# A change to a kernel

A Trainium2 kernel in raw Bass. Each change is traced through the code before it is run; then its result is given, and at the end why.

## The inputs

The reference program's inputs, by name, type and shape:

~~~text
x: float32 [8, 256, 256]
ctx_1024: float32 [8, 120, 256]
mask_1x1xSxS2_ik0: int32 [1, 1, 256, 120]
L0_xattn_w_q: float32 [256, 256]
L0_xattn_w_k: float32 [256, 256]
L0_xattn_w_v: float32 [256, 256]
L0_xattn_w_o: float32 [256, 256]
L0_ffn_gate_w: float32 [256, 64]
L0_ffn_shared_gate_w: float32 [256, 1]
L0_ffn_shared_gate_up_w: float32 [256, 1024]
L0_ffn_shared_down_w: float32 [512, 256]
L0_ffn_expert_gate_up_w: float32 [64, 256, 256]
L0_ffn_expert_down_w: float32 [64, 128, 256]
L1_xattn_W_q: float32 [256, 256]
L1_xattn_b_q: float32 [256]
L1_xattn_W_k: float32 [256, 256]
L1_xattn_b_k: float32 [256]
L1_xattn_W_v: float32 [256, 256]
L1_xattn_b_v: float32 [256]
L1_xattn_W_o: float32 [256, 256]
L1_xattn_b_o: float32 [256]
L1_ffn_gate_weight: float32 [32, 256]
L1_ffn_gate_bias: float32 [32]
L1_ffn_w_gate: float32 [32, 256, 128]
L1_ffn_w_up: float32 [32, 256, 128]
L1_ffn_w_down: float32 [32, 128, 256]
L1_ffn_shared_w_gate: float32 [256, 128]
L1_ffn_shared_w_up: float32 [256, 128]
L1_ffn_shared_w_down: float32 [128, 256]
L1_ffn_anchor_w_gate: float32 [16, 256, 64]
L1_ffn_anchor_w_up: float32 [16, 256, 64]
L1_ffn_anchor_w_down: float32 [16, 64, 256]
~~~

## The kernel

This version passes the check below. Parts that the changes do not touch are left out, as marked.

~~~python
import numpy as np
import concourse.bass as bass
from concourse import mybir
from contextlib import ExitStack
F32 = mybir.dt.float32
I32 = mybir.dt.int32
U32 = mybir.dt.uint32
ALU = mybir.AluOpType
ACT = mybir.ActivationFunctionType
AX = mybir.AxisListType
P = 128
D = 256
NT = 16
NB = 8
SK = 120
H = 16
ROW = 280
E0 = 64
CAP = 128
R1 = 32
NA = 16
E1 = R1 + NA
T1 = 128
# ... lines 24 to 26 left out
NEW = 22
EARLY = 3
BIG = 65536.0
SEG = 17
DUM = R1 * SEG
SEG_A = DUM + 1
DUM_A = SEG_A + NA * SEG
BIG1 = 131072.0
OFF = 30000.0
# ... lines 36 to 41 stand in the diff
def constants():
    p = np.arange(P, dtype=np.float32)[:, None]
    j = np.arange(P, dtype=np.float32)[None, :]
    t = np.arange(NT, dtype=np.float32)[None, :, None] * P + p[:, :, None]
    k = np.arange(8, dtype=np.float32)[None, None, :]
    parts = [
        ("ident", (p == j)),
        ("upper", (p < j)),
        ("ones", np.ones((P, P))),
        ("d0", (t * K0 + k - OFF).reshape(P, -1)),
# ... lines 52 to 54 left out
        ("step", np.broadcast_to(np.where(j == 0, -1, P * j)[:, :16], (P, 16))),
        ("nb1", np.broadcast_to(BIG1 - P * (SEG * j + (j >= R1))[:, :E1], (P, E1))),
        ("part", p),
        ("pad", np.full((P, 8), NEG)),
        ("side", np.concatenate([p % 32 < 16, p % 32 >= 16], 1)),
        ("pair", np.broadcast_to((j[:, :64] < 16) | (j[:, :64] >= 48), (P, 64))),
    ]
    at, place, cols = 0, {}, []
    for name, a in parts:
        place[name] = (at, a.shape[1])
# ... lines 65 to 70 stand in the diff
    def wait_ge(self, name, n):
        if n > self.had.get(name, 0):
            self.engine.wait_ge(self.sems[name], n)
            self.had[name] = n
# ... lines 75 to 77 left out
    def up(self):
        self.n += 1
        return self.sem, 1
WNAMES = ["wq0", "wk0", "wv0", "wo0", "wq1", "wk1", "wv1", "wo1"]
SIGNALS = (
    ["l_c", "l_ct", "l_mask", "l_wr0", "l_s0", "l_small", "out"]
    + [f"l_x{i}" for i in range(4)] + ["l_" + n for n in WNAMES]
# ... lines 85 to 98 stand in the diff
    place = constants()[1]
    ncst = sum(n for _, n in place.values())
    buf0 = nc.dram_tensor("buf0", [E0 * P, ROW], F32)
    buf1 = nc.dram_tensor("buf1", [(DUM_A + 1) * P, ROW], F32)
    yb0 = nc.dram_tensor("yb0", [2048 * K0, D], F32)
    yb1 = nc.dram_tensor("yb1", [2048 * 6, D], F32)
    yba = nc.dram_tensor("yba", [2048, D], F32)
    x_d = a["x"].rearrange("b s d -> (b s) d").rearrange("(n p) d -> p n d", p=P)
    out_d = out.rearrange("b s d -> (b s) d").rearrange("(n p) d -> p n d", p=P)
    with ExitStack() as ctx:
        def sb(name, shape, dt=F32):
            return ctx.enter_context(nc.sbuf_tensor(name, shape, dt))
        PS = ctx.enter_context(nc.psum_tensor("PS", [P, 8, 512], F32))
        C = sb("C", [P, ncst])
        def cst(name):
            o, n = place[name]
            return C[:, o:o + n]
# ... lines 116 to 128 left out
        TE = sb("TE", [P, NTL])
        TI = sb("TI", [P, NTL], I32)
# ... lines 131 to 145 left out
        SUM = sb("SUM", [P, 2, 64])
# ... lines 147 to 156 left out
        Z = sb("Z", [P, ROW])
        TU = sb("TU", [P, NTL], I32)
        PAD = sb("PAD", [P, E1], I32)
        TOT = sb("TOT", [P, E1])
# ... lines 161 to 165 left out
        R = sb("R", [P, NR])
# ... lines 167 to 191 left out
        SM = reg(3 * 960).rearrange("p (s h k) -> p s h k", s=3, h=8)
# ... lines 193 to 198 left out
        SEL = reg(256).rearrange("p (s e) -> p s e", s=4)
# ... lines 200 to 207 left out
        EWR = [R[:, o:o + 768] for o in ring_at]
# ... lines 209 to 211 left out
        W1 = R[:, 0:24576].rearrange("p (e n) -> p e n", e=R1)
        WA = R[:, 24576:28672].rearrange("p (l n) -> p l n", l=NA)
        WD = R[0:64, 28672:32768].rearrange("p (l n) -> p l n", l=NA)
        YF = R[:, 0:NT * 1536].rearrange("p (s n) -> p s n", s=NT)
        YA = R[:, 24576:24576 + NT * D].rearrange("p (s n) -> p s n", s=NT)
        CM3 = SG0R[:, 0:E1 * 16].rearrange("p (e j) -> p e j", j=16)
        PADF = SG0R[:, E1 * 16:E1 * 17]
        sg1 = WS1[:, 0:256].rearrange("p (c n) -> p c n", c=2)
        su1 = WS1[:, 256:512].rearrange("p (c n) -> p c n", c=2)
# ... lines 221 to 226 stand in the diff
        def chunks(name):
            return a[name].rearrange("(c p) n -> p c n", p=P)
# ... lines 229 to 233 left out
        def misc(*key):
            return PS[:, spot[key], 0:256]
# ... lines 236 to 241 left out
        def tr2(e, out_, src):
            e.transpose(out_[:, 0:128], src[:, 0:128], ident)
            return e.transpose(out_[:, 128:256], src[:, 128:256], ident)
        def pause(n):
            for _ in range(n):
                yield
        def step(active):
            for g in list(active):
# ... lines 250 to 256 stand in the diff
                w.wait_ge(f"sc{s}", (n // 6 + 1) * 128 if l == 0 else (3 if s < 4 else 2) * 128 + (n // 6 + 1) * 112)
        def waits_x(w, l, n):
            if l == 0:
                w.wait_ge(f"l_x{n // 4}", 16)
            elif n in (0, 2):
                w.wait_ge("d_xc", n // 2 + 1)
            else:
                w.wait_ge("p_xc", 1 if n == 1 else n - 1)
        def sweep(l, main, prepare, finish, first, behind, each=None):
# ... lines 266 to 283 left out
        def _(e):
            w = Once(e, S)
            def attention(l, behind, ready):
# ... lines 287 to 299 left out
                if l:
                    w.wait_ge("d_xt", E0)
                    w.wait_ge("d_ac", E0)
# ... lines 303 to 384 left out
                def finish(n, active):
# ... lines 386 to 393 left out
                    mm(e, bank("wo", n, sem="d_x", n=16 * l + n + 1), pairs).then_inc(S["s_wo"], 1)
                    yield from pause(16)
                    w.wait_ge("d_hr", 16 * l + n + 1)
                    tr2(e, bank("h2t", n, sem="a_h2t", n=16 * l + n + 1), HR[:, n % 6, 0:D]).then_inc(S["s_h2t"], 1)
# ... lines 398 to 404 left out
                        yield from pause(18)
                    else:
# ... lines 407 to 413 stand in the diff
                        w.wait_ge("d_sum", 17 + n)
                    elif n:
                        w.wait_ge("d_sum", n)
# ... lines 417 to 419 left out
                    mm(e, m[:, 0:wd], [(upper, SEL[:, s, 0:wd]), (ones, SUM[:, k, 0:wd])]).then_inc(S["s_ps"], 1)
                    done.add(n)
                def main(u, slot):
# ... lines 423 to 425 left out
                    elif slot == 2 and 0 <= v < NU:
                        turn(v, 0)
                    elif slot == 3:
# ... lines 429 to 431 left out
                            scores(u + 1)
                done = set()
# ... lines 434 to 440 stand in the diff
                    yield from pause(8)
                    w.wait_ge("d_cnt", 4)
                    bank("tab", sem="d_tab", n=1)
                    m = PS[:, spot[1, "tab"], :]
                    for o, col in ((0, 3), (NTL, 2)):
                        e.matmul(m[:, o:o + T1], CNT[:, col:col + 1].broadcast_to([P, P]), ident, start=True, stop=True)
                        x = e.matmul(m[:, o + T1:o + NTL], CNT[:, col + 4:col + 5].broadcast_to([P, P]), ident[:, 0:TA],
# ... lines 448 to 450 left out
            def shared(l, nchunk, gate, up, down, ready, groups):
                k = nchunk * groups[0]
                for g in groups:
# ... lines 454 to 468 left out
                    for i in range(nchunk):
                        ws = k % 2
                        if k > 1:
                            w.wait_ge("d_as", 16 * l + k - 1)
# ... lines 473 to 476 left out
                    for j in range(4):
                        n, bk = 4 * g + j, (4, 6)[j % 2]
                        w.wait_ge("d_as", 16 * l + k)
                        if n > 1:
                            w.wait_ge("d_add", 16 * l + n - 1)
                        mm(e, PS[:, bk, 0:256],
                           [(AS_[:, (z0 + i) % 4, j * P:j * P + P], down(i)) for i in range(nchunk)]).then_inc(S["s_dn"], 1)
# ... lines 484 to 488 left out
            def turn_rows(i):
                j = i if i < E0 else i - E0
                w.wait_ge(f"bx{j % 4}", 16 * ((0 if i < E0 else 16) + j // 4 + 1))
                if j > 1:
                    w.wait_ge("d_xt", i - 1)
                tr2(e, PS[:, j % 2, 0:256], BX[:, j % 4, 0:D]).then_inc(S["s_ta"], 1)
            w.wait_ge("d_as", 4 * EARLY)
            w.wait_ge("d_add", 4 * EARLY)
            w.wait_ge("d_lg", 16)
            w.wait_ge("d_ps", 16)
            for i in range(E0 + 3):
                if i < E0:
                    turn_rows(i)
                if 0 <= i - 1 < E0:
# ... lines 503 to 509 stand in the diff
                        x = mm(e, PS[:, 2 + j % 2, o * P:o * P + P],
                               [(EWR[s][:, k * 256 + o * P:k * 256 + o * P + P], XT[:, j % 3, k, :]) for k in range(2)])
                    x.then_inc(S["s_g"], 1)
                if 0 <= i - 3 < E0:
                    j = i - 3
                    w.wait_ge("d_ac", j + 1)
                    if j > 1:
                        w.wait_ge("a_yt", j - 1)
                    e.matmul(PS[:, 4 + j % 2, 0:256], AC[:, j % 3, :], EWR[j % NEW][:, 512:768], start=True, stop=True).then_inc(
                        S["s_y"], 1)
            w.wait_ge("d_xt", E0)
            w.wait_ge("d_ac", E0)
# ... lines 522 to 530 left out
            w.wait_ge("d_add", 32)
            w.wait_ge("d_as", 20)
            w.wait_ge("a_sco", 16)
            w.wait_ge("d_cx", 32)
# ... lines 535 to 553 stand in the diff
                                     start=(k == 0), stop=(k == 1))
                    x.then_inc(S["s_g"], 1)
                if 0 <= i - 2 < NTL:
                    j, wd = i - 2, width(i - 2)
                    w.wait_ge("d_ac", E0 + j + 1)
                    if j > 1:
                        w.wait_ge("a_at", j - 1)
                    e.transpose(PS[0:wd, 6 + j % 2, 0:P], AC[:, j % 2, 0:wd], ident).then_inc(S["s_t2"], 1)
                if 0 <= i - 3 < NTL:
                    j, wd = i - 3, width(i - 3)
# ... lines 564 to 570 stand in the diff
        def _(e):
            w = Once(e, S)
            def w_load(i):
                dst, src, sem = (AW1 if i > 3 else AW0)[:, i % 4, :, :], chunks(WNAMES[i]), S["l_" + WNAMES[i]]
                if i % 4 < 3:
                    e.dma_start(dst, src).then_inc(sem, 16)
                else:
                    e.dma_start(dst[:, 0, :], src[:, 0, :]).then_inc(sem, 16)
                    e.dma_start(dst[0:64, 1, :], src[64:P, 1, :]).then_inc(sem, 16)
                    e.dma_start(dst[64:P, 1, :], src[0:64, 1, :]).then_inc(sem, 16)
            def x_load(i):
                e.dma_start(X[:, 4 * i:4 * i + 4, :], x_d[:, 4 * i:4 * i + 4, :]).then_inc(S[f"l_x{i}"], 16)
            e.dma_start(C[:, :], a["cst"]).then_inc(S["l_c"], 16)
# ... lines 584 to 596 left out
            for dst, src in (
                    (BV, a["bv"].partition_broadcast(P)), (BO[:, :], a["bo"].unsqueeze(0)), (BQK[:, :], a["bqk"]),
                    (GB[:, :], a["gbias"].partition_broadcast(P)), (WR1[:, :, :], chunks("gate1")),
                    (sg1, chunks("sg1")), (su1, chunks("su1")), (sd1, a["sd1"])):
# ... lines 601 to 611 stand in the diff
                    w.wait_ge("s_s", 64)
                    w.wait_ge("s_o", 32)
# ... lines 614 to 622 stand in the diff
                if i >= 4:
                    w.wait_ge("s_ta", i - 3)
                    w.wait_ge("d_wc", i - 3)
                e.dma_start(BX[:, i % 4, :], buf0[i * P:i * P + P, :]).then_inc(S[f"bx{i % 4}"], 16)
            for i in range(NT - 6, NT):
# ... lines 628 to 640 left out
            def yl_loads():
                for s in range(3):
                    w.wait_ge(f"yt{s}", 16 * ((E0 - s + 2) // 3))
# ... lines 644 to 651 left out
                waits_x(w, 1, NT - 1)
                w.wait_ge("s_v", 16)
                for g in range(2):
                    w1_load(g)
            yl_loads()
            w.wait_ge("s_wo", 32)
            w.wait_ge("s_o", 64)
            w.wait_ge("s_s", 128)
            for g in range(2, 6):
                w1_load(g)
            def pad(x):
# ... lines 663 to 684 stand in the diff
                else:
                    w.wait_ge("s_ta", E0)
                    w.wait_ge("d_wc", E0)
                e.dma_start(BX[:, i % 4, :], buf1t[bass.ds(r, 1), :, :].rearrange("a p r -> (a p) r")).then_inc(
# ... lines 689 to 698 stand in the diff
                if i < 8:
# ... lines 700 to 711 stand in the diff
                w.wait_ge(f"yt{s}", 16 * ((E0 + NTL - s + 2) // 3))
            for g in range(4):
                e.dma_start(YA[:, 4 * g:4 * g + 4, :], yva[:, 4 * g:4 * g + 4, :]).then_inc(S[f"ya{g}"], 16)
        @block.gpsimd
        def _(e):
            w = Once(e, S)
            e.memset(Z[:, :], 0.0).then_inc(S["p_z"], 1)
            e.memset(VAR, 0.0).then_inc(S["p_va"], 1)
            e.memset(SUM[:, :, :], 0.0).then_inc(S["p_set"], 1)
            e.memset(R8[:, :, :, :], NEG).then_inc(S["p_set"], 1)
            e.memset(GS[:, :, :], NEG).then_inc(S["p_set"], 1)
            def scatter(l, n):
                w.wait_ge("d_ri", 16 * l + n + 1)
# ... lines 725 to 727 left out
                for k in range(K1 if l else K0):
                    keep_pace(l)
                    e.indirect_dma_start(
# ... lines 731 to 733 left out
                        bounds_check=((DUM_A + 1) if l else E0) * P - 1, oob_is_err=False).then_inc(S[f"sc{n % 6}"], 16)
# ... lines 735 to 738 left out
            def keep_pace(l):
                u, slot = at_now
                if 0 <= u < NU:
                    if l == 0:
                        w.wait_ge(("d_cap", "d_cap", "d_mx", "d_mx", "a_ex", "a_ex")[slot], 2 * u + (1, 2, 1, 2, 2, 2)[slot])
                    else:
# ... lines 745 to 751 stand in the diff
                yield
            sweep(0, main, nothing, finish_of(0), None, [])
            def put_back(i, yb, bound):
                w.wait_ge("a_yt", i + 1)
                w.wait_ge("d_di", i + 1)
                j = i if i < E0 else i - E0
                e.indirect_dma_start(
                    out=yb[:, :], out_offset=bass.IndirectOffsetOnAxis(ap=DI[:, j:j + 1].bitcast(U32), axis=0),
                    in_=YT[:, i % 3, :], in_offset=None, bounds_check=bound, oob_is_err=False).then_inc(S[f"yt{i % 3}"], 16)
# ... lines 761 to 763 left out
            def y_add():
                for n in range(NT):
                    if n not in (0, 2):
# ... lines 767 to 769 left out
                        for wd in (512, 256):
                            w.wait_ge("p_y", py.n)
                            e.tensor_tensor(yl[:, 0:wd], yl[:, 0:wd], yl[:, wd:2 * wd], ALU.add).then_inc(*py.up())
                        w.wait_ge("p_y", py.n)
                        w.wait_ge("d_add", 16 if n >= 4 * EARLY else 4 * EARLY)
                        e.tensor_tensor(X[:, n, :], X[:, n, :], yl[:, 0:256], ALU.add).then_inc(S["p_xc"], 1)
                    yield from pause(7)
# ... lines 777 to 783 stand in the diff
            w = Once(e, S)
# ... lines 785 to 787 left out
            for u in (DUM, DUM_A):
                e.dma_start(buf1[u * P:u * P + P, :], Z[:, :]).then_inc(S["z_dum"], 16)
            b0f = buf0.rearrange("a b -> (a b)").rearrange("(p r n) -> p r n", p=P, n=ROW)
            y0f = yb0.rearrange("a b -> (a b)").rearrange("(p r n) -> p r n", p=P, n=D)
            places = [(b0f, r) for r in range(0, 64, 8)] + [(y0f, r) for r in range(0, 128, 8)]
            cleared = [0]
            def clear_one():
                if cleared[0] < len(places):
                    flat, r0 = places[cleared[0]]
                    cleared[0] += 1
                    wd = flat.shape[2]
                    e.dma_start(flat[:, r0:r0 + 8, :], Z[:, 0:wd].unsqueeze(1).broadcast_to([P, 8, wd])).then_inc(
                        S["z_b0" if cleared[0] <= 8 else "z_y0"], 16)
            def attention(l, each, behind, ready):
                for half in range(2):
                    w.wait_ge("s_kt", 4 * l + half + 1)
                    src = PS[:, half, 0:480].rearrange("p (b k) -> p b k", b=4)
                    for side in range(2):
                        dst = KALL[:, 0, 4 * half:4 * half + 4, side, :]
                        if l == 0:
                            w.wait_ge("l_c", 16)
                            e.activation(dst, src, ACT.Copy, scale=cst("side")[:, side:side + 1]).then_inc(S["a_kt"], 1)
                        else:
                            w.wait_ge("d_bq", 2)
                            e.activation(dst, src, ACT.Identity, bias=BKM[:, side:side + 1],
                                         scale=cst("side")[:, side:side + 1]).then_inc(S["a_kt"], 1)
# ... lines 814 to 818 left out
                def prepare(b):
# ... lines 820 to 824 left out
                    for i in range(2):
# ... lines 826 to 828 left out
                        e.copy(HT[:, s, :, i * P:i * P + P], two(misc(l, "ht", 2 * b + i))).then_inc(S["a_ht"], 1)
# ... lines 830 to 842 left out
                def exps(u, half):
                    z = u % 3
                    src = SM[:, z, 4 * half:4 * half + 4, :] if l == 0 else ps_scores(u, half)
# ... lines 846 to 911 left out
            def shared(l, nchunk, ready, groups):
                k = nchunk * groups[0]
                for g in groups:
                    while any(4 * g + j not in ready for j in range(4)):
                        yield
                    for i in range(nchunk):
# ... lines 918 to 920 left out
                        if k > 1:
                            w.wait_ge("d_as", (0, 16)[l] + k - 1)
# ... lines 923 to 930 left out
            def yt_out(i):
                j = i if i < E0 else i - E0
                w.wait_ge("s_y", i + 1)
                w.wait_ge("d_wc", i + 1)
                if i > 2:
                    w.wait_ge(f"yt{i % 3}", 16 * (i // 3))
                e.activation(YT[:, i % 3, :], PS[:, 4 + j % 2, 0:256], ACT.Copy, scale=WC[:, j % 8:j % 8 + 1]).then_inc(
                    S["a_yt"], 1)
            for i in range(E0 + 3):
                if 0 <= i - 1 < E0:
                    j = i - 1
                    w.wait_ge("s_g", j + 1)
                    if j > 1:
                        w.wait_ge("d_ac", j - 1)
# ... lines 945 to 951 left out
            attention(1, None, [shared(1, 1, ready1, range(4))], ready1)
# ... lines 953 to 983 stand in the diff
                    if j > 1:
                        w.wait_ge("d_ac", E0 + j - 1)
                    e.activation(SL[:, j % 2, 0:wd], PS[:, 2 + j % 2, 0:wd], ACT.Silu).then_inc(S["a_sl"], 1)
                if 0 <= i - 2 < NTL:
                    j, wd = i - 2, width(i - 2)
                    w.wait_ge("s_t2", j + 1)
                    if j > 1:
                        w.wait_ge("s_y", E0 + j - 1)
                    e.copy(AT[0:wd, j % 2, :], PS[0:wd, 6 + j % 2, 0:P]).then_inc(S["a_at"], 1)
# ... lines 993 to 999 left out
        def _(e):
# ... lines 1001 to 1010 left out
            def attention(l, route, rows, first, behind, ready, xc):
                for half in range(2):
                    w.wait_ge("s_kt", 4 * l + half + 3)
                    src = PS[:, 2 + half, 0:480].rearrange("p (b k) -> p b k", b=4)
                    for side in range(2):
                        dst, keep = KALL[:, 1, 4 * half:4 * half + 4, side, :], cst("side")[:, side:side + 1]
                        if l == 0:
                            e.tensor_scalar(dst, src, keep, None, ALU.mult).then_inc(S["d_kt"], 1)
                        else:
                            e.tensor_scalar(dst, src, BQK[:, 3:4], keep, ALU.add, ALU.mult).then_inc(S["d_kt"], 1)
# ... lines 1021 to 1089 left out
                def divide(n):
# ... lines 1091 to 1093 left out
                    if n > 1:
                        w.wait_ge("s_wo", 16 * l + n - 1)
                    e.tensor_tensor(CXT[:, s, :, :], two(PS[:, 6, 0:256]), two(RCT[:, s, :]), ALU.mult).then_inc(S["d_cx"], 1)
                def finish(n, active):
                    gs = 2 + n % 2
                    yield from pause(5)
                    w.wait_ge("s_wo", 16 * l + n + 1)
                    e.tensor_tensor(X[:, n, :], misc(l, "wo", n), X[:, n, :], ALU.add).then_inc(S["d_x"], 1)
# ... lines 1102 to 1106 left out
                    e.tensor_scalar(HR[:, n % 6, 0:D], X[:, n, :], MV[:, gs, 0, 0:1], NW[:, gs, 1, 0:1],
                                    ALU.subtract, ALU.mult).then_inc(S["d_hr"], 1)
                    yield from pause(8)
# ... lines 1110 to 1116 stand in the diff
                    if slot == 0 and here:
                        cap(u, 0) if l == 0 else highest(u, 0)
                    elif slot == 1 and here and l == 0:
                        cap(u, 1)
                    elif slot == 2 and here:
                        highest(u, 0 if l == 0 else 1)
                    elif slot == 3 and here and l == 0:
                        highest(u, 1)
                    elif slot == 4:
# ... lines 1126 to 1130 left out
            def shared(l, nchunk, ready, add, groups):
                k = nchunk * groups[0]
                for g in groups:
                    while any(4 * g + j not in ready for j in range(4)):
                        yield
                    for i in range(nchunk):
# ... lines 1137 to 1142 left out
                        e.tensor_tensor(AS_[:, z, :], SS_[:, ws, :], PS[:, 2 * ws + 1, :], ALU.mult).then_inc(S["d_as"], 1)
# ... lines 1144 to 1171 left out
                e.tensor_tensor(SEL[:, s, :], RP[:, s, :], LG[:, s, :], ALU.not_equal).then_inc(S["d_sel"], 1)
# ... lines 1173 to 1196 left out
                e.tensor_tensor(SUM[:, 1 - k, :], SUM[:, k, :], SEL[:, s, :], ALU.add).then_inc(S["d_sum"], 1)
# ... lines 1198 to 1207 left out
                e.tensor_scalar(RI[:, n % 6, :], K8[:, s, :], -1.0, BIG, ALU.mult, ALU.add).then_inc(S["d_ri"], 1)
# ... lines 1209 to 1217 left out
            e.tensor_scalar(BQK[:, 0:2], BQK[:, 0:2], 0.25, None, ALU.mult).then_inc(S["d_bq"], 1)
# ... lines 1219 to 1221 left out
            def matches(i, scalar):
                j = i if i < E0 else i - E0
                ids, dd, ww = (BX[:, j % 4, o:o + 8] for o in (256, 264, 272))
                e.scalar_tensor_tensor(out=JK[:, j % 2, 0, :], in0=ids, scalar=scalar, in1=dd, op0=ALU.is_equal, op1=ALU.mult,
                                       accum_out=DF[:, j % 4:j % 4 + 1]).then_inc(*dv.up())
                t = dv.n
                if j > 7:
                    w.wait_ge("a_yt", i - 7)
                e.scalar_tensor_tensor(out=JK[:, j % 2, 1, :], in0=ids, scalar=scalar, in1=ww, op0=ALU.is_equal, op1=ALU.mult,
                                       accum_out=WC[:, j % 8:j % 8 + 1]).then_inc(S["d_wc"], 1)
                w.wait_ge("dv", t)
                e.tensor_scalar(DI[:, j:j + 1], DF[:, j % 4:j % 4 + 1], OFF, None, ALU.add).then_inc(S["d_di"], 1)
# ... lines 1234 to 1238 left out
                e.tensor_copy(XT[:, j % 3, :, :], two(PS[:, j % 2, 0:256])).then_inc(S["d_xt"], 1)
# ... lines 1240 to 1251 left out
                    e.tensor_tensor(AC[:, j % 3, :], SL[:, j % 2, :], PS[:, 2 + j % 2, P:2 * P], ALU.mult).then_inc(S["d_ac"], 1)
# ... lines 1253 to 1265 left out
                        e.tensor_tensor(X[:, n, :], X[:, n, :], yl[:, 0:256], ALU.add).then_inc(S["d_xc"], 1)
                    xc.add(n)
                    yield from pause(7)
            def route1(n):
# ... lines 1270 to 1274 left out
                e.tensor_copy(mk[:, R1:40], cst("pad")[:, 0:8]).then_inc(*dv.up())
# ... lines 1276 to 1343 left out
                e.tensor_tensor(SEL[:, s, 0:R1], RP[:, s, 16:16 + R1], mk[:, 0:R1], ALU.not_equal).then_inc(*dv.up())
# ... lines 1345 to 1349 left out
                e.tensor_tensor(eq, idf[:, 0:6].unsqueeze(2).broadcast_to([P, 6, R1]),
                                cst("iota")[:, 0:R1].unsqueeze(1).broadcast_to([P, 6, R1]), ALU.is_equal).then_inc(*dv.up())
                t = dv.n
                yield
                w.wait_ge("dv", tc2)
# ... lines 1355 to 1360 stand in the diff
                yield
                w.wait_ge("dv", t)
# ... lines 1363 to 1376 left out
                e.reciprocal(SC1[:, s, 2:3], SC1[:, s, 1:2]).then_inc(*dv.up())
                t = dv.n
# ... lines 1379 to 1392 stand in the diff
                t = dv.n
                yield
                w.wait_ge("dv", t)
                e.max(K8[:, s, :], KEY[:, s, 0:E1]).then_inc(*dv.up())
# ... lines 1397 to 1399 left out
                e.tensor_scalar(RI[:, n % 6, :], K8[:, s, :], -1.0, BIG1, ALU.mult, ALU.add).then_inc(S["d_ri"], 1)
                pos_done.add(n)
            def add1(n, bank):
                e.tensor_tensor(X[:, n, :], PS[:, bank, 0:256], X[:, n, :], ALU.add).then_inc(S["d_add"], 1)
# ... lines 1404 to 1418 stand in the diff
                w.wait_ge("dv", dv.n)
                e.tensor_reduce(TIL[:, :], CM3, AX.X, ALU.add).then_inc(*dv.up())
                yield
                w.wait_ge("dv", dv.n)
                two_ = ((slice(0, R1), R1 - 1, 0, DUM), (slice(R1, E1), NA - 1, SEG_A, DUM_A))
                for es, top, lowest, dummy in two_:
                    e.tensor_tensor_scan(CUM[:, es], ones[:, 0:es.stop - es.start], TIL[:, es], 0.0, ALU.mult, ALU.add).then_inc(
# ... lines 1426 to 1428 left out
                w.wait_ge("d_pad", 1)
                part = cst("part")
                for i, (es, top, lowest, dummy) in enumerate(two_):
                    c = CNT[:, 4 * i:4 * i + 4]
                    e.tensor_scalar(CMP[:, es], CUM[:, es], part, 0.0, ALU.is_le, ALU.add, accum_out=c[:, 0:1]).then_inc(*dv.up())
# ... lines 1434 to 1437 left out
                for i, (es, top, lowest, dummy) in enumerate(two_):
                    c = CNT[:, 4 * i:4 * i + 4]
                    e.tensor_scalar(c[:, 2:3], c[:, 0:1], float(SEG), c[:, 1:2], ALU.mult, ALU.subtract).then_inc(*dv.up())
# ... lines 1441 to 1443 left out
                    e.tensor_scalar(c[:, 2:3], c[:, 2:3], float(dummy), None, ALU.min).then_inc(S["d_cnt"], 1)
                    e.tensor_scalar(c[:, 3:4], c[:, 0:1], float(top), None, ALU.min).then_inc(S["d_cnt"], 1)
# ... lines 1446 to 1448 left out
                e.tensor_copy(TI[:, :], m[:, 0:NTL]).then_inc(*dv.up())
                e.tensor_copy(TE[:, 0:T1], m[:, 0:T1]).then_inc(*dv.up())
                e.tensor_scalar(TE[:, T1:NTL], m[:, T1:NTL], float(R1), None, ALU.add).then_inc(*dv.up())
                e.tensor_copy(TU[:, :], m[:, NTL:2 * NTL]).then_inc(S["d_tab"], 1)
            combine = y_add()
            for _ in shared(0, 4, ready0, add0, range(EARLY, 4)):
                next(combine, None)
            ready1 = set()
# ... lines 1457 to 1463 stand in the diff
                w.wait_ge("d_add", 32)
                e.tensor_tensor(X[:, n, :], X[:, n, :], yl[:, 512:768], ALU.add).then_inc(*dv.up())
                e.tensor_tensor(yl[:, 0:256], yl[:, 0:256], yl[:, 256:512], ALU.add).then_inc(*dv.up())
                w.wait_ge("dv", dv.n)
                e.tensor_tensor(X[:, n, :], X[:, n, :], yl[:, 0:256], ALU.add).then_inc(S["d_xf"], 1)
            w.wait_ge("d_tab", 1)
            for i in range(NTL + 3):
# ... lines 1471 to 1477 stand in the diff
                    if j > 1:
# ... lines 1479 to 1494 stand in the diff
    g = {k: np.asarray(v) for k, v in inputs.items()}
    c = np.ascontiguousarray
    arrays = {
        "x": g["x"],
        "cst": constants()[0],
        "ctxT": c(g["ctx_1024"].reshape(NB * SK, D).T),
        "mask": c(g["mask_1x1xSxS2_ik0"].reshape(256, SK)),
# ... lines 1502 to 1504 left out
        "wv1": g["L1_xattn_W_v"], "wo1": g["L1_xattn_W_o"],
        "bqk": np.concatenate([g["L1_xattn_b_q"].reshape(2, P).T, g["L1_xattn_b_k"].reshape(2, P).T], 1),
# ... lines 1507 to 1517 stand in the diff
    for name, v in arrays.items():
        v = np.ascontiguousarray(v)
        feed["in_" + name] = v
        args[name] = nc.dram_tensor("in_" + name, v.shape, mybir.dt.from_np(v.dtype), kind="ExternalInput").ap()
    out = nc.dram_tensor("out_0", (NB, 256, D), F32, kind="ExternalOutput").ap()
# ... lines 1523 to 1525 left out
~~~

## The check

Each version is built for the chip and then run in the instruction-level simulator with its race detector on. The run must end, and the outputs must be finite and agree with the reference within bounds. A version can fail by a data race, a semaphore race, a deadlock, NaN or inf, wrong values, a read of memory that it has not written, or a refusal by the build. The simulator fills memory that was never written with NaN and refuses most reads of bytes that still belong to an earlier tile. The race detector takes semaphore waits and drains, with what follows from them, as order. Queue order serves between TensorE's matmuls and transposes, except in the row-tile case below; on another engine it does not order a compute instruction's write after an earlier compute instruction's read, whatever the distance. It also counts as data races, when nothing orders them, two engines on one PSUM bank and 32-partition quadrant, reads included; two matmuls from different row tiles of one tiling mode into one bank and quadrant; and two Pool instructions in which different Q7 cores both read or both write the same 16 partitions, the cores being counted from each operand's start partition. A wait on an engine's compute instruction covers its earlier compute instructions. Most reads of SBUF or PSUM bytes last written under another tensor's name are refused, padding included.

## Change 1, to the kernel above

~~~diff
--- before.py
+++ after.py
@@ -36,6 +36,7 @@
 NEG = -3.0e38
 EPS = 1e-5
 NTL = T1 + TA
+AHEAD, EVERY = 48, 4
 NU = 2 * NT
 LEAD = 9
 NR = 33856
@@ -65,6 +66,16 @@
         at += a.shape[1]
         cols.append(np.asarray(a, np.float32))
     return np.ascontiguousarray(np.concatenate(cols, 1)), place
+def tile_order():
+    order, anchors = list(range(AHEAD)), list(range(T1, NTL))
+    for i in range(AHEAD, T1):
+        order.append(i)
+        if (i + 1 - AHEAD) % EVERY == 0:
+            order.append(anchors.pop(0))
+    return order + anchors
+ORDER = tile_order()
+ROUTED = ORDER.index(T1 - 1) + 1
+FIRST_A = ORDER.index(T1)
 class Once:
     def __init__(self, engine, sems):
         self.engine, self.sems, self.had = engine, sems, {}
@@ -85,14 +96,14 @@
     + [f"sc{i}" for i in range(6)] + ["z_b0", "z_y0", "z_dum"]
     + [f"ew{i}" for i in range(NEW // 2)] + [f"bx{i}" for i in range(4)] + [f"yt{i}" for i in range(3)]
     + [f"yl{i}" for i in range(3)] + [f"w1_{i}" for i in range(8)] + [f"wa_{i}" for i in range(4)]
-    + ["pad_s", "pad_a"] + [f"yf{i}" for i in range(4)] + [f"ya{i}" for i in range(4)]
+    + ["pad_s", "pad_a", "pad_b"] + [f"yf{i}" for i in range(4)] + [f"ya{i}" for i in range(4)]
     + ["p_z", "p_va", "p_set", "p_y", "p_xc"]
     + ["s_kt", "s_tr", "s_q", "s_v", "s_s", "s_t", "s_o", "s_wo", "s_h2t", "s_rt", "s_ps"]
     + ["s_gu", "s_dn", "s_ta", "s_g", "s_t2", "s_y", "s_tot", "s_tab"]
     + ["a_own", "a_kt", "a_ln", "a_ht", "a_q", "a_ex", "a_pt", "a_rc", "a_ln2", "a_h2t", "a_d", "a_sig", "a_ew", "a_sco"]
     + ["a_ss", "a_sl", "a_at", "a_yt"]
     + ["dv", "d_ln", "d_h", "d_v", "d_cap", "d_mx", "d_pt", "d_cx", "d_x", "d_ln2", "d_hr", "d_lg", "d_sn", "d_sel", "d_ps"]
-    + ["d_sum", "d_ri", "d_as", "d_add", "d_xt", "d_wc", "d_di", "d_ac", "d_va", "d_kt", "d_bq", "d_xc", "d_tot", "d_pad", "d_cnt"]
+    + ["d_sum", "d_ri", "d_as", "d_add", "d_xt", "d_wc", "d_di", "d_ac", "d_kt", "d_bq", "d_xc", "d_tot", "d_pad", "d_cnt"]
     + ["d_tab", "d_te", "d_xf", "d_out"]
 )
 def build(nc, a, out):
@@ -221,6 +232,7 @@
         sd1 = WS1[:, 512:768]
         yv0 = yb0.rearrange("(t k) d -> t (k d)", k=K0)
         yv1 = yb1.rearrange("(t k) d -> t (k d)", k=6)
+        yv1p = yv1.rearrange("(n p) m -> p n m", p=P)
         yva = yba.rearrange("(n p) d -> p n d", p=P)
         buf1t = buf1.rearrange("(u p) r -> u p r", p=P)
         S = {name: ctx.enter_context(nc.semaphore(name)) for name in SIGNALS}
@@ -250,7 +262,7 @@
                 if next(g, "end") == "end":
                     active.remove(g)
         def width(i):
-            return P if i < T1 else 64
+            return P if ORDER[i] < T1 else 64
         def scattered(w, l, n):
             if l or n >= 0:
                 s = n % 6
@@ -407,7 +419,7 @@
                         w.wait_ge("l_small", 128)
                         m = bank("rt", n, sem="a_sco", n=n + 1)
                         mm(e, m[:, 0:R1], [(H2T[:, i, n * P:n * P + P], WR1[:, i, :]) for i in range(2)]).then_inc(S["s_rt"], 1)
-                        yield from pause(30)
+                        yield from pause(21)
                     wd = E1 if l else 64
                     w.wait_ge("d_sel", 16 * l + n + 1)
                     if l:
@@ -434,7 +446,6 @@
                 def tables():
                     while NT - 1 not in done:
                         yield
-                    yield from pause(4)
                     w.wait_ge("d_sum", 33)
                     m = bank("tot", sem="d_tot", n=1)
                     mm(e, m[:, 0:E1], [(ones, SUM[:, 0, 0:E1])]).then_inc(S["s_tot"], 1)
@@ -503,7 +514,7 @@
                     j = i - 1
                     s = j % NEW
                     w.wait_ge("d_xt", j + 1)
-                    w.wait_ge(f"ew{s // 2}", 64 * (j // NEW + 1))
+                    w.wait_ge(f"ew{s // 2}", 32 * (j // NEW + 1))
                     if j > 1:
                         w.wait_ge("d_ac", j - 1)
                     for o in range(2):
@@ -535,19 +546,19 @@
             regs = {}
             for i in range(NTL + 3):
                 if i < NTL:
-                    regs[i] = e.value_load(TI[0:1, i:i + 1], min_val=0, max_val=(R1 if i < T1 else NA) - 1)
+                    regs[i] = e.value_load(TI[0:1, ORDER[i]:ORDER[i] + 1], min_val=0, max_val=(R1 if ORDER[i] < T1 else NA) - 1)
                     turn_rows(E0 + i)
                 if 0 <= i - 1 < NTL:
                     j, wd = i - 1, width(i - 1)
                     w.wait_ge("d_xt", E0 + j + 1)
-                    if j < T1:
-                        w.wait_ge(f"w1_{min(j // 4, 7)}", 160 if j // 4 > 5 else 80)
+                    if ORDER[j] < T1:
+                        w.wait_ge(f"w1_{min(ORDER[j] // 4, 7)}", 16)
                     else:
                         for g in range(4):
-                            w.wait_ge(f"wa_{g}", 80)
+                            w.wait_ge(f"wa_{g}", 32)
                     if j > 1:
                         w.wait_ge("d_ac", E0 + j - 1)
-                    src = W1 if j < T1 else WA
+                    src = W1 if ORDER[j] < T1 else WA
                     for k in range(2):
                         x = e.matmul(PS[:, 2 + j % 2, 0:2 * wd], XT[:, j % 3, k, :],
                                      src[:, bass.ds(regs[j], 1), k * 2 * wd:(k + 1) * 2 * wd].rearrange("p a n -> p (a n)"),
@@ -564,7 +575,7 @@
                     w.wait_ge("a_at", j + 1)
                     if j > 1:
                         w.wait_ge("a_yt", E0 + j - 1)
-                    src = W1[:, bass.ds(regs[j], 1), 512:768] if j < T1 else WD[:, bass.ds(regs[j], 1), :]
+                    src = W1[:, bass.ds(regs[j], 1), 512:768] if ORDER[j] < T1 else WD[:, bass.ds(regs[j], 1), :]
                     e.matmul(PS[:, 4 + j % 2, 0:256], AT[0:wd, j % 2, :], src.rearrange("p a n -> p (a n)"),
                              start=True, stop=True).then_inc(S["s_y"], 1)
         @block.sync
@@ -601,11 +612,7 @@
                 e.dma_start(dst, src).then_inc(S["l_small"], 16)
             def w1_load(g):
                 es = slice(4 * g, 4 * g + 4)
-                for k in range(2):
-                    for o, nm in enumerate(("w1g", "w1u")):
-                        e.dma_start(W1[:, es, k * 256 + o * P:k * 256 + o * P + P],
-                                    a[nm][es, k * P:k * P + P, :].rearrange("e p n -> p e n")).then_inc(S[f"w1_{g}"], 16)
-                e.dma_start(W1[:, es, 512:768], a["w1d"][es].rearrange("e p n -> p e n")).then_inc(S[f"w1_{g}"], 16)
+                e.dma_start(W1[:, es, :], a["w1"][:, es, :]).then_inc(S[f"w1_{g}"], 16)
             def e0_load(i):
                 s = i % NEW
                 if 5 <= i < NEW:
@@ -614,9 +621,7 @@
                     w.wait_ge("s_wo", 16)
                 if i >= NEW:
                     w.wait_ge("s_y", i - NEW + 1)
-                e.dma_start(EWR[s][:, 0:512].rearrange("p (c n) -> p c n", c=2),
-                            a["egu"][i].rearrange("(c p) n -> p c n", p=P)).then_inc(S[f"ew{s // 2}"], 16)
-                e.dma_start(EWR[s][:, 512:768], a["ed"][i]).then_inc(S[f"ew{s // 2}"], 16)
+                e.dma_start(EWR[s], a["ew"][i]).then_inc(S[f"ew{s // 2}"], 16)
             for i in range(NEW):
                 e0_load(i)
             def bx0_load(i):
@@ -663,22 +668,23 @@
                 w.wait_ge("d_pad", 1)
                 r = e.value_load(PAD[0:1, x:x + 1], min_val=0, max_val=DUM_A * P)
                 e.dma_start(buf1[bass.ds(r, P), :], Z[:, :]).then_inc(S["pad_s"], 16)
-            for x in range(16):
+            for x in range(0, 16, 2):
                 pad(x)
             def bx1_load(i):
                 w.wait_ge("d_tab", 1)
-                r = e.value_load(TU[0:1, i:i + 1], min_val=0, max_val=DUM_A)
+                r = e.value_load(TU[0:1, ORDER[i]:ORDER[i] + 1], min_val=0, max_val=DUM_A)
                 if i == 0:
                     for n in range(NT - 6, NT):
                         scattered(w, 1, n)
                     w.wait_ge("z_dum", 32)
                 if i < 16:
+                    w.wait_ge("pad_s", 16 * 8)
+                    w.wait_ge("pad_a", 16 * 8)
+                elif i == 16:
                     w.wait_ge("pad_s", 16 * 16)
-                elif i == 16:
-                    w.wait_ge("pad_s", 16 * 24)
-                    w.wait_ge("pad_a", 16 * 8)
-                elif i == T1:
-                    w.wait_ge("pad_s", 16 * 40)
+                    w.wait_ge("pad_b", 16 * 8)
+                elif i == FIRST_A:
+                    w.wait_ge("pad_s", 16 * 32)
                 if i >= 4:
                     w.wait_ge("s_ta", E0 + i - 3)
                     w.wait_ge("d_wc", E0 + i - 3)
@@ -689,10 +695,10 @@
                     S[f"bx{i % 4}"], 16)
             def yf_load(n):
                 if n == 0:
-                    w.wait_ge("s_y", E0 + T1)
+                    w.wait_ge("s_y", E0 + ROUTED)
                     for s in range(3):
-                        w.wait_ge(f"yt{s}", 16 * ((E0 + T1 - s + 2) // 3))
-                e.dma_start(YF[:, n, :], yv1[n * P:n * P + P, :]).then_inc(S[f"yf{n % 4}"], 16)
+                        w.wait_ge(f"yt{s}", 16 * ((E0 + ROUTED - s + 2) // 3))
+                e.dma_start(YF[:, 2 * n:2 * n + 2, :], yv1p[:, 2 * n:2 * n + 2, :]).then_inc(S[f"yf{n % 4}"], 16)
             for i in range(4):
                 bx1_load(i)
             for i in range(NTL + 3):
@@ -700,12 +706,12 @@
                     pad(16 + 2 * i)
                 if i + 4 < NTL:
                     bx1_load(i + 4)
-                if 32 <= i < 48:
-                    pad(i)
-                n = (i - T1 - 4) // 2
-                if i - T1 - 4 >= 0 and i % 2 == 0 and n < NT:
+                if 10 <= i < 26:
+                    pad(22 + i)
+                n = i - ROUTED - 3
+                if 0 <= n < NB:
                     if n >= 4:
-                        w.wait_ge("d_xf", n - 3)
+                        w.wait_ge("d_xf", 2 * (n - 3))
                     yf_load(n)
             w.wait_ge("s_y", E0 + NTL)
             for s in range(3):
@@ -745,7 +751,7 @@
                         w.wait_ge(("d_mx", "a_ex", "d_mx", "a_ex", "a_ex", "a_ex")[slot], 64 + 2 * u + (1, 1, 2, 2, 2, 2)[slot])
             def finish_of(l):
                 def finish(n, active):
-                    yield from pause(59 if l else 57)
+                    yield from pause(53 if l else 57)
                     yield from scatter(l, n)
                 return finish
             def nothing(*_):
@@ -777,7 +783,7 @@
             py = Chain(S["p_y"])
             sweep(1, main, nothing, finish_of(1), y_add(), [])
             for i in range(NTL):
-                yb, bound = (yb1, 2048 * 6 - 1) if i < T1 else (yba, 2047)
+                yb, bound = (yb1, 2048 * 6 - 1) if ORDER[i] < T1 else (yba, 2047)
                 put_back(E0 + i, yb, bound)
         @block.scalar
         def _(e):
@@ -953,31 +959,24 @@
             def pad(x):
                 w.wait_ge("d_pad", 1)
                 r = e.value_load(PAD[0:1, x:x + 1], min_val=0, max_val=DUM_A * P)
-                e.dma_start(buf1[bass.ds(r, P), :], Z[:, :]).then_inc(S["pad_a"], 16)
-            def w1_load(g, first):
-                es = slice(4 * g + first, 4 * g + first + 2)
-                for k in range(2):
-                    for o, nm in enumerate(("w1g", "w1u")):
-                        e.dma_start(W1[:, es, k * 256 + o * P:k * 256 + o * P + P],
-                                    a[nm][es, k * P:k * P + P, :].rearrange("e p n -> p e n")).then_inc(S[f"w1_{g}"], 16)
-                e.dma_start(W1[:, es, 512:768], a["w1d"][es].rearrange("e p n -> p e n")).then_inc(S[f"w1_{g}"], 16)
+                e.dma_start(buf1[bass.ds(r, P), :], Z[:, :]).then_inc(S["pad_a" if x < 16 else "pad_b"], 16)
+            def w1_load(g):
+                es = slice(4 * g, 4 * g + 4)
+                e.dma_start(W1[:, es, :], a["w1"][:, es, :]).then_inc(S[f"w1_{g}"], 16)
             def wa_load(g):
                 ls = slice(4 * g, 4 * g + 4)
-                for k in range(2):
-                    for o, nm in enumerate(("wag", "wau")):
-                        e.dma_start(WA[:, ls, k * P + o * 64:k * P + o * 64 + 64],
-                                    a[nm][ls, k * P:k * P + P, :].rearrange("l p n -> p l n")).then_inc(S[f"wa_{g}"], 16)
-                e.dma_start(WD[:, ls, :], a["wad"][ls].rearrange("l p n -> p l n")).then_inc(S[f"wa_{g}"], 16)
+                e.dma_start(WA[:, ls, :], a["wa"][:, ls, :]).then_inc(S[f"wa_{g}"], 16)
+                e.dma_start(WD[:, ls, :], a["wd"][:, ls, :]).then_inc(S[f"wa_{g}"], 16)
+            w.wait_ge("s_wo", 32)
+            for x in range(1, 32, 2):
+                pad(x)
             w.wait_ge("d_tab", 1)
-            w.wait_ge("s_wo", 32)
             w.wait_ge("d_ri", 32)
             for i in range(NTL + 3):
-                if i < 16 and i % 2:
-                    pad(16 + i)
-                if i in (0, 3, 6, 9):
-                    w1_load(6 + i // 6, 2 * (i // 3 % 2))
-                if i in (30, 42, 54, 66):
-                    wa_load((i - 30) // 12)
+                if i in (0, 3):
+                    w1_load(6 + i // 3)
+                if i in (28, 32, 36, 40):
+                    wa_load((i - 28) // 4)
                 if 0 <= i - 1 < NTL:
                     j, wd = i - 1, width(i - 1)
                     w.wait_ge("s_g", E0 + j + 1)
@@ -1110,7 +1109,7 @@
                     ready.add(n)
                     yield from pause(4)
                     yield from route(n)
-                    yield from pause(9 if l else 11)
+                    yield from pause(1 if l else 11)
                     yield from rows(n)
                 def main(u, slot):
                     here, v = 0 <= u < NU, u - 1
@@ -1355,6 +1354,10 @@
                 e.tensor_scalar(SEL[:, s, R1:E1], cst("iota")[:, 0:NA], SC1[:, s, 4:5], None, ALU.is_equal).then_inc(
                     S["d_sel"], 1)
                 w.wait_ge("dv", t)
+                w.wait_ge("d_sel", 16 + n + 1)
+                w.wait_ge("d_sum", 17 + n)
+                w.wait_ge("s_ps", 16 + n)
+                e.tensor_tensor(SUM[:, 1 - z, 0:E1], SUM[:, z, 0:E1], SEL[:, s, 0:E1], ALU.add).then_inc(S["d_sum"], 1)
                 e.tensor_tensor(eq, eq, sco.unsqueeze(1).broadcast_to([P, 6, R1]), ALU.mult).then_inc(*dv.up())
                 t = dv.n
                 e.tensor_scalar(idf[:, 6:7], SC1[:, s, 4:5], float(R1), None, ALU.add).then_inc(*dv.up())
@@ -1379,14 +1382,21 @@
                 yield
                 w.wait_ge("dv", t)
                 e.tensor_scalar(hr[:, 272:278], EW8[:, s, 0:6], SC1[:, s, 2:3], 0.2, ALU.mult, ALU.mult).then_inc(*dv.up())
+            def totals():
+                w.wait_ge("s_tot", 1)
+                e.tensor_copy(TOT[:, :], misc(1, "tot")[:, 0:E1]).then_inc(S["d_tot"], 1)
+                w.wait_ge("d_tot", 1)
+                w.wait_ge("s_wo", 32)
+                e.tensor_tensor(PADF[:, :], TOT[:, :], cst("nb1"), ALU.subtract).then_inc(*dv.up())
+                w.wait_ge("dv", dv.n)
+                e.tensor_scalar(PAD[:, :], PADF[:, :], BIG1, None, ALU.add).then_inc(S["d_pad"], 1)
             def rows1(n):
-                s, k = n % 4, n % 2
+                if n == NT - 1:
+                    totals()
+                s = n % 4
                 PO = misc(1, "ps", n)[:, 0:E1]
                 w.wait_ge("s_ps", 16 + n + 1)
                 e.tensor_tensor(T2_[:, s, 0:E1], cst("nb1"), PO, ALU.subtract).then_inc(S["d_ps"], 1)
-                w.wait_ge("d_sum", 17 + n)
-                w.wait_ge("d_sel", 16 + n + 1)
-                e.tensor_tensor(SUM[:, 1 - k, 0:E1], SUM[:, k, 0:E1], SEL[:, s, 0:E1], ALU.add).then_inc(S["d_sum"], 1)
                 yield
                 w.wait_ge("d_ps", 16 + n + 1)
                 e.tensor_tensor(KEY[:, s, 0:E1], SEL[:, s, 0:E1], T2_[:, s, 0:E1], ALU.mult).then_inc(*dv.up())
@@ -1404,15 +1414,6 @@
             def tables():
                 while NT - 1 not in pos_done:
                     yield
-                w.wait_ge("s_tot", 1)
-                e.tensor_copy(TOT[:, :], misc(1, "tot")[:, 0:E1]).then_inc(S["d_tot"], 1)
-                yield
-                w.wait_ge("d_tot", 1)
-                w.wait_ge("s_wo", 32)
-                e.tensor_tensor(PADF[:, :], TOT[:, :], cst("nb1"), ALU.subtract).then_inc(*dv.up())
-                yield
-                w.wait_ge("dv", dv.n)
-                e.tensor_scalar(PAD[:, :], PADF[:, :], BIG1, None, ALU.add).then_inc(S["d_pad"], 1)
                 e.tensor_tensor(CM3, TOT[:, :].unsqueeze(2).broadcast_to([P, E1, 16]),
                                 cst("step").unsqueeze(1).broadcast_to([P, E1, 16]), ALU.is_gt).then_inc(*dv.up())
                 yield
@@ -1457,7 +1458,7 @@
             attention(1, route1, rows1, combine, [shared(1, 1, ready1, add1, range(4)), tables()], ready1, xc)
             def yf_add(n):
                 yl = YF[:, n, :]
-                w.wait_ge(f"yf{n % 4}", 16 * (n // 4 + 1))
+                w.wait_ge(f"yf{n // 2 % 4}", 16 * (n // 8 + 1))
                 e.tensor_tensor(yl[:, 0:768], yl[:, 0:768], yl[:, 768:1536], ALU.add).then_inc(*dv.up())
                 t = dv.n
                 w.wait_ge("dv", t)
@@ -1471,7 +1472,7 @@
                 if i < NTL:
                     xt_copy(E0 + i)
                     w.wait_ge(f"bx{i % 4}", 16 * (16 + i // 4 + 1))
-                    matches(E0 + i, TE[:, i:i + 1])
+                    matches(E0 + i, TE[:, ORDER[i]:ORDER[i] + 1])
                 if 0 <= i - 1 < NTL:
                     j, wd = i - 1, width(i - 1)
                     w.wait_ge("a_sl", E0 + j + 1)
@@ -1479,16 +1480,20 @@
                         w.wait_ge("s_t2", j - 1)
                     e.tensor_tensor(AC[:, j % 2, 0:wd], SL[:, j % 2, 0:wd], PS[:, 2 + j % 2, wd:2 * wd], ALU.mult).then_inc(
                         S["d_ac"], 1)
-                n = (i - T1 - 4) // 2
-                if i - T1 - 4 >= 0 and i % 2 == 0 and 2 <= n < NT:
-                    yf_add(n - 2)
-            for n in range(NT - 2, NT):
+                if ROUTED + 6 <= i:
+                    yf_add(i - ROUTED - 6)
+            for n in range(NTL + 3 - ROUTED - 6, NT):
                 yf_add(n)
             for g in range(4):
                 ns = slice(4 * g, 4 * g + 4)
                 w.wait_ge(f"ya{g}", 16)
                 w.wait_ge("d_xf", 4 * g + 4)
                 e.tensor_tensor(X[:, ns, :], X[:, ns, :], YA[:, ns, :], ALU.add).then_inc(S["d_out"], 1)
+def by_partition(gate, up, down=None):
+    n = gate.shape[0]
+    both = np.stack([gate.reshape(n, 2, P, -1), up.reshape(n, 2, P, -1)], 3)
+    a = both.transpose(2, 0, 1, 3, 4).reshape(P, n, -1)
+    return a if down is None else np.concatenate([a, down.transpose(1, 0, 2)], 2)
 def kernel(**inputs):
     import concourse.bacc as _bacc
     from concourse.bass_utils import run_bass_kernel_spmd as _run
@@ -1507,11 +1512,13 @@
         "bv": g["L1_xattn_b_v"], "bo": g["L1_xattn_b_o"],
         "gate0": np.concatenate([g["L0_ffn_gate_w"], g["L0_ffn_shared_gate_w"]], 1),
         "sgu0": g["L0_ffn_shared_gate_up_w"], "sd0": g["L0_ffn_shared_down_w"],
-        "egu": g["L0_ffn_expert_gate_up_w"], "ed": g["L0_ffn_expert_down_w"],
+        "ew": np.concatenate([g["L0_ffn_expert_gate_up_w"].reshape(E0, 2, P, D).transpose(0, 2, 1, 3).reshape(E0, P, 2 * D),
+                              g["L0_ffn_expert_down_w"]], 2),
         "gate1": c(g["L1_ffn_gate_weight"].T), "gbias": g["L1_ffn_gate_bias"],
-        "w1g": g["L1_ffn_w_gate"], "w1u": g["L1_ffn_w_up"], "w1d": g["L1_ffn_w_down"],
+        "w1": by_partition(g["L1_ffn_w_gate"], g["L1_ffn_w_up"], g["L1_ffn_w_down"]),
         "sg1": g["L1_ffn_shared_w_gate"], "su1": g["L1_ffn_shared_w_up"], "sd1": g["L1_ffn_shared_w_down"],
-        "wag": g["L1_ffn_anchor_w_gate"], "wau": g["L1_ffn_anchor_w_up"], "wad": g["L1_ffn_anchor_w_down"],
+        "wa": by_partition(g["L1_ffn_anchor_w_gate"], g["L1_ffn_anchor_w_up"]),
+        "wd": c(g["L1_ffn_anchor_w_down"].transpose(1, 0, 2)),
     }
     nc = _bacc.Bacc("TRN2", target_bir_lowering=False, num_devices=1)
     feed, args = {}, {}
~~~

### Trace

1. The diff in order.
 - Constants: `AHEAD, EVERY = 48, 4`, then `tile_order()`, `ORDER`, `ROUTED`, `FIRST_A`.
 - Signals: `pad_b` is added and `d_va` is dropped. View `yv1p` is added over `yb1`.
 - `width` goes through `ORDER`.
 - PE: two pauses change. `ew` waits go from 64 to 32, `w1_` waits to 16 and `wa_` waits to 32. `TI` and the weight source are picked by `ORDER`.
 - SP: `w1_load` and `e0_load` become one DMA each. `pad(x)` covers even x from 0 to 14, and x 32 to 47 moves to `10 <= i < 26`. `bx1_load` has new pad waits. `yf_load` moves two tiles.
 - Pool: a pause changes, and `put_back` picks its target by `ORDER`.
 - ACT: odd pads 1 to 31 come before the tile loop, on `pad_a` and `pad_b`. Whole `w1` and `wa` loads follow.
 - DVE: the `SUM` update moves from `rows1` to `route1`, `totals()` moves out of `tables`, and `TE` and `yf_add` are reindexed.
 - Host: `by_partition`, `ew`, `w1`, `wa`, `wd`.

2. Order. `range(48)` comes first, then routed tiles with one anchor after 51, 55, ..., 127. Anchor T1 sits at position 52, so `FIRST_A` = 52. Before tile 127 stand 127 routed tiles and 19 anchors, so it is at 146 and `ROUTED` = 147. `TA` is on a left-out line. 2048 rows over 16 anchors need at most 32 tiles of 128, so 32 and NTL = 160 are taken.

3. Host layouts. `stack(..., 3)` gives [n, 2, P, 2, m], and the transpose gives [P, n, 2, 2, m]. With m = 128 that is k*256 + o*128, then down at 512 to 768, which matches `W1`. With m = 64 it is k*128 + o*64, 256 wide, which matches `WA`. `wd` is [64, 16, 256], like `WD`. `ew` is 2*256 + 256 = 768, the width of `EWR[s]`. All are float32 DMAs between equal shapes.

4. Weight semaphores. Slots 2m and 2m+1 share `ew{m}`, with one DMA of 16 each, so 32 per round is the full count. A second-round load waits `s_y` at i-NEW+1, after the slot's last reader. `w1_0` to `w1_5` receive one DMA from SP, `w1_6` and `w1_7` one from ACT, so 16 is exact. `wa_g` receives two, so 32 is exact. The last `wa` load comes at ACT i = 40, before the first anchor tile at 52, so no cycle forms.

5. `SUM` in `route1`. Could it overwrite what PE still reads? Matmul n-1 reads one half of `SUM`, and update n writes that half. The new lines wait `s_ps` at 16+n, which covers matmul n-1, and `d_sum` at 17+n, which covers the previous update. `d_sel` at 16+n+1 covers `SEL`. The update for n = 15 brings `d_sum` to 33, which PE awaits before `tot`. The definition of `z` is left out. The overwrite is ordered.

6. `totals()`. It waits `s_tot`, which PE gives after its n = 15 turn and `d_sum` 33. That value is already produced in `route1(15)`, and `totals` runs before DVE waits `s_ps` 32, which PE gives before `s_tot`. No mutual wait is visible. `PADF` is written after `s_wo` 32. `CM3` still reads `TOT` after `d_tot`.

7. `yf`. SP issues `yf_load(0..7)` at i = 150 to 157. The first waits `s_y` at E0+147, so every routed read of `W1` is done, and then the `yt` counts. Each `yt` semaphore has at most one transfer outstanding, because `yt_out` waits the previous one before `a_yt`. DVE runs `yf_add(0)` at 153 and `yf_add(9)` at 162, then 10 to 15. `yf_load(4)` waits `d_xf` 2, given by DVE at i = 154, whose rows SP loaded at i = 150. `yf_load(5)` waits 4, given at DVE i = 156. Semaphores `n // 2 % 4` and `16 * (n // 8 + 1)` match the loads. Nothing circular appears.

8. ACT pads. The loop runs x = 1, 3, ..., 31: eight go to `pad_a` (x < 16) and eight to `pad_b`. The waits are `pad_a` 128 and `pad_b` 128, each the full total of its semaphore. No later increment exists on either, so these two waits are exact.

9. SP pads. Before `bx1_load(0)` there are eight pads on `pad_s`, and the wait is `16 * 8` = 128. At that point exactly eight were issued. `Once` remembers 128, so loads 1 to 15 emit no new wait. That one is exact.

10. The second `pad_s` wait. The loop body is, in order: `if i < 8: pad(16 + 2 * i)`, `bx1_load(i + 4)`, `if 10 <= i < 26: pad(22 + i)`. At i = 0 to 7, x = 16, 18, ..., 30 are issued, eight more, 16 in total. At i = 10 `pad(32)` is issued, the 17th. At i = 11 `pad(33)` is issued, the 18th. At i = 12 `bx1_load(16)` emits `w.wait_ge("pad_s", 16 * 16)`, that is 256, while 18 * 16 = 288 can arrive. Can 256 be met without pads 16 to 30 all landed?

11. Looking for an order that prevents it: between the pads of i = 7 and `pad(32)` SP waits `s_ta` and `d_wc` for earlier tiles. Those follow from `bx` transfers, not from any `pad_s` transfer. `pad(32)` itself waits only `d_pad`, already met. All 18 come from SP. The Trainium skill's page "DMA: Bandwidth & Descriptors" says completion is not FIFO per issuing engine, and that two DMAs in flight on one semaphore let a later one's early increments fill the count. So increments of x = 32 and 33 can stand in for x = 30, and `bx1_load(16)` may read pad rows whose zeros have not landed. The old placement, `32 <= i < 48`, put these pads after that wait, which then counted 24 of 24.

12. The third wait, at `FIRST_A`: `bx1_load(52)` runs at i = 48, and the last `pad(47)` was issued at i = 25. The count is 32 of 32, `16 * 32`, exact.

13. Weighing. Layouts, weight counts, `yf` recycling and the moved `SUM` update close on printed lines. The `pad_s` wait at 256 is met by different sets of increments, and the program fixes this on every schedule since two surplus pads always precede it. A data race on `buf1` would be its consequence, but the ambiguous wait is what a detector should meet first. The forecast is a semaphore race on `pad_s`. The remaining doubt is whether earlier pads are seen as finished by some left-out line.

Verdict before the run: it fails with a semaphore race (chance of passing: 12 in 100).

### Result

The version passed the check. It also gave the right result on a Trainium2 chip.

## Why change 1 passed

A near version failed with a semaphore race:

~~~text
SemaphoreRace: SP (I-10540) waits for semaphore $162 pad_a >= 128, which can be met by Activation (I-17683) (incremented it to 16), Activation (I-17697) (incremented it to 32), Activation (I-17711) (incremented it to 48), Activation (I-17725) (incremented it to 64), Activation (I-17739) (incremented it to 80), Activation (I-17753) (incremented it to 96), Activation (I-17767) (incremented it to 112), Activation (I-17781) (incremented it to 128) and also by Activation (I-17711) (incremented it to 48), Activation (I-17725) (incremented it to 64), Activation (I-17739) (incremented it to 80), Activation (I-17753) (incremented it to 96), Activation (I-17767) (incremented it to 112), Activation (I- [cut]
~~~

From that version to this one:

~~~diff
--- before.py
+++ after.py
@@ -97,5 +97,5 @@
     + [f"ew{i}" for i in range(NEW // 2)] + [f"bx{i}" for i in range(4)] + [f"yt{i}" for i in range(3)]
     + [f"yl{i}" for i in range(3)] + [f"w1_{i}" for i in range(8)] + [f"wa_{i}" for i in range(4)]
-    + ["pad_s", "pad_a"] + [f"yf{i}" for i in range(4)] + [f"ya{i}" for i in range(4)]
+    + ["pad_s", "pad_a", "pad_b"] + [f"yf{i}" for i in range(4)] + [f"ya{i}" for i in range(4)]
     + ["p_z", "p_va", "p_set", "p_y", "p_xc"]
     + ["s_kt", "s_tr", "s_q", "s_v", "s_s", "s_t", "s_o", "s_wo", "s_h2t", "s_rt", "s_ps"]
@@ -104,5 +104,5 @@
     + ["a_ss", "a_sl", "a_at", "a_yt"]
     + ["dv", "d_ln", "d_h", "d_v", "d_cap", "d_mx", "d_pt", "d_cx", "d_x", "d_ln2", "d_hr", "d_lg", "d_sn", "d_sel", "d_ps"]
-    + ["d_sum", "d_ri", "d_as", "d_add", "d_xt", "d_wc", "d_di", "d_ac", "d_va", "d_kt", "d_bq", "d_xc", "d_tot", "d_pad", "d_cnt"]
+    + ["d_sum", "d_ri", "d_as", "d_add", "d_xt", "d_wc", "d_di", "d_ac", "d_kt", "d_bq", "d_xc", "d_tot", "d_pad", "d_cnt"]
     + ["d_tab", "d_te", "d_xf", "d_out"]
 )
@@ -683,5 +683,5 @@
                 elif i == 16:
                     w.wait_ge("pad_s", 16 * 16)
-                    w.wait_ge("pad_a", 16 * 16)
+                    w.wait_ge("pad_b", 16 * 8)
                 elif i == FIRST_A:
                     w.wait_ge("pad_s", 16 * 32)
@@ -960,5 +960,5 @@
                 w.wait_ge("d_pad", 1)
                 r = e.value_load(PAD[0:1, x:x + 1], min_val=0, max_val=DUM_A * P)
-                e.dma_start(buf1[bass.ds(r, P), :], Z[:, :]).then_inc(S["pad_a"], 16)
+                e.dma_start(buf1[bass.ds(r, P), :], Z[:, :]).then_inc(S["pad_a" if x < 16 else "pad_b"], 16)
             def w1_load(g):
                 es = slice(4 * g, 4 * g + 4)
~~~

The near version put all sixteen ACT pads, x = 1 to 31, on `pad_a`, back to back with no landing awaited, while SP waited for 128. The message shows the first eight ACT pads (x = 1 to 15) meeting that, and also a set starting at the third increment. The rule comes from the message and the DMA page: increments in flight together on one semaphore can fill a count. `S["pad_a" if x < 16 else "pad_b"]` with `w.wait_ge("pad_b", 16 * 8)` leaves eight increments per semaphore, so each wait needs all of them.

The other risk is `w.wait_ge("pad_s", 16 * 16)`, with eighteen SP pads issued. `bx1_load(15)` comes earlier and waits `s_ta` at `E0 + 12`. PE gives that after tile 11's `bx` transfer, which SP issued after `pad(30)`. The DMA page says an engine's semaphore write lands only after its earlier writes. Pads and `BX` loads both span 128 rows, likely on the same 16 engines, so pads 0 to 30 and their increments have landed before the wait; `pad(32)` and `pad(33)` are surplus. That the detector closes it by this chain is likely; no message names it.

The trace in hindsight. Step 11 went wrong: "Those follow from `bx` transfers, not from any `pad_s` transfer." It assumed that a `bx` completion says nothing about an earlier pad. It cited the warning that completion is not FIFO per issuing engine, but that warning's example is a k = 1 DMA behind a k = 16 one. The same page says the increment is strongly ordered behind every earlier write of its SDMA engine. Tracing `w.wait_ge("s_ta", E0 + i - 3)` for i = 15 gives tile 11, loaded at SP trip 7 just after `pad(30)`; with equal 128-row shapes, and so likely the same engines, that load covers all sixteen pads. Step 10's count of eighteen issued pads is right, but step 13 turned it into an ambiguous wait. Step 8 correctly closed the split of `pad_a` and `pad_b`, the place where the near version failed.

To carry over. When DMAs sharing a semaphore are moved ahead of a wait on it, count the surplus, then check whether an intervening wait on a later DMA of the same queue, over the same engines, already proves the needed ones landed. A back-to-back run with no such wait, whose surplus increments are ordered neither after the wait nor after the increments it counts, needs its full count or a semaphore per group.
